# A change to a kernel

A Trainium2 kernel in Tile. Each change is traced through the code before it is run; then its result is given, and at the end why.

## The reference

~~~python
import numpy as np
import jax
import jax.numpy as jnp
def _softmax(x, axis=-1):
    return jax.nn.softmax(x, axis=axis)
def _gelu(x):
    return jax.nn.gelu(x, approximate=True)
def _silu(x):
    return jax.nn.silu(x)
def _sigmoid(x):
    return jax.nn.sigmoid(x)
def _layernorm(x, axis=-1, eps=1e-05):
    m = jnp.mean(x, axis=axis, keepdims=True)
    v = jnp.var(x, axis=axis, keepdims=True)
    return (x - m) / jnp.sqrt(v + eps)
def _scatter_add(tgt, idx, src, axis=0):
    return tgt.at[idx].add(src)
def _segment_sum(src, seg, n):
    return jax.ops.segment_sum(src, seg, n)
kernel_name = 'mk_cond_resid_d1_seqx_r4_8c6c49'
def setup_inputs(seed: int=0):
    np.random.seed(seed)
    _w = jnp.asarray
    def _rec_inputs():
        import jax
        import jax.numpy as jnp
        _rk = jax.random.key(seed)
        x = -0.0002928 + 1 * jax.random.normal(jax.random.fold_in(_rk, 1), (64, 64, 256), jnp.float32)
        _lenS = 64 - jax.random.randint(jax.random.fold_in(_rk, 7), (64,), 0, max(1, 64 // 4) + 1, jnp.int32)
        _lenS2 = 64 - jax.random.randint(jax.random.fold_in(_rk, 8), (64,), 0, max(1, 64 // 4) + 1, jnp.int32)
        cond_256 = -0.106481 + 1.03144 * jax.random.normal(jax.random.fold_in(_rk, 11), (64, 64), jnp.float32)
        return (x, cond_256)
    x, cond_256 = _rec_inputs()
    def _L0_cond_setup():
        import jax, jax.numpy as jnp
        import numpy as np
        TOP_K = 2
        EPS = 1e-06
        B, S, H, G, E, M = (2, 512, 256, 64, 8, 512)
        key = jax.random.key(seed)
        ks = jax.random.split(key, 16)
        s_h = 1.0 / np.sqrt(H)
        s_g = 1.0 / np.sqrt(G)
        s_m = 1.0 / np.sqrt(M)
        return {'x': jax.random.normal(ks[0], (B, S, H), jnp.float32), 'genre_embed': jax.random.normal(ks[1], (B, 1, G), jnp.float32), 'rms_w': jnp.ones((H,), jnp.float32), 'wg_W': jax.random.normal(ks[2], (H, E), jnp.float32) * s_h, 'wg_b': jnp.zeros((E,), jnp.float32), 'gg_W': jax.random.normal(ks[3], (G, E), jnp.float32) * s_g, 'gg_b': jnp.zeros((E,), jnp.float32), 'W1': jax.random.normal(ks[4], (E, H, M), jnp.float32) * s_h, 'b1': jnp.zeros((E, M), jnp.float32), 'W2': jax.random.normal(ks[5], (E, M, M), jnp.float32) * s_m, 'b2': jnp.zeros((E, M), jnp.float32), 'W3': jax.random.normal(ks[6], (E, M, H), jnp.float32) * s_m, 'b3': jnp.zeros((E, H), jnp.float32)}
    _L0_cond_all = _L0_cond_setup()
    _L0_cond_in = {k: v for k, v in _L0_cond_all.items() if k in ('rms_w', 'wg_W', 'wg_b', 'gg_W', 'gg_b', 'W1', 'b1', 'W2', 'b2', 'W3', 'b3')}
    del _L0_cond_all
    return {'x': x, 'cond_256': cond_256, 'L0_cond_rms_w': _L0_cond_in['rms_w'], 'L0_cond_wg_W': _L0_cond_in['wg_W'], 'L0_cond_wg_b': _L0_cond_in['wg_b'], 'L0_cond_gg_W': _L0_cond_in['gg_W'], 'L0_cond_gg_b': _L0_cond_in['gg_b'], 'L0_cond_W1': _L0_cond_in['W1'], 'L0_cond_b1': _L0_cond_in['b1'], 'L0_cond_W2': _L0_cond_in['W2'], 'L0_cond_b2': _L0_cond_in['b2'], 'L0_cond_W3': _L0_cond_in['W3'], 'L0_cond_b3': _L0_cond_in['b3']}
def reference(x, cond_256, L0_cond_rms_w, L0_cond_wg_W, L0_cond_wg_b, L0_cond_gg_W, L0_cond_gg_b, L0_cond_W1, L0_cond_b1, L0_cond_W2, L0_cond_b2, L0_cond_W3, L0_cond_b3):
    import jax
    import jax.numpy as jnp
    def _L0_cond_ref(x, genre_embed, rms_w, wg_W, wg_b, gg_W, gg_b, W1, b1, W2, b2, W3, b3):
        import jax, jax.numpy as jnp
        import numpy as np
        TOP_K = 2
        EPS = 1e-06
        E = W1.shape[0]
        var = jnp.mean(x * x, axis=-1, keepdims=True)
        xn = rms_w * (x * jax.lax.rsqrt(var + EPS))
        gate = xn @ wg_W + wg_b + (genre_embed @ gg_W + gg_b)
        gate_w = jax.nn.softmax(gate, axis=-1)
        topk_w, topk_i = jax.lax.top_k(gate_w, TOP_K)
        cw = jnp.sum(jax.nn.one_hot(topk_i, E, dtype=x.dtype) * topk_w[..., None], axis=-2)
        h1 = jax.nn.relu(jnp.einsum('bsh,ehm->bsem', x, W1) + b1)
        h2 = jax.nn.relu(jnp.einsum('bsem,emn->bsen', h1, W2) + b2)
        out_e = jnp.einsum('bsen,enh->bseh', h2, W3) + b3
        return jnp.einsum('bseh,bse->bsh', out_e, cw)
    x = x + _L0_cond_ref(x, cond_256[:, None, :], L0_cond_rms_w, L0_cond_wg_W, L0_cond_wg_b, L0_cond_gg_W, L0_cond_gg_b, L0_cond_W1, L0_cond_b1, L0_cond_W2, L0_cond_b2, L0_cond_W3, L0_cond_b3)
    return x
_drawn_inputs = setup_inputs
def setup_inputs(seed=0):
    import zlib
    import numpy as np
    out = dict(_drawn_inputs(seed))
    spreads = {'L0_cond_rms_w': (1.0, 0.2),
     'L0_cond_wg_b': (0.0, 0.1),
     'L0_cond_gg_b': (0.0, 0.1),
     'L0_cond_b1': (0.0, 0.32),
     'L0_cond_b2': (0.0, 0.1),
     'L0_cond_b3': (0.0, 0.1)}
    factors = {}
    for name, (base, spread) in spreads.items():
        noise = np.random.default_rng([zlib.crc32(name.encode()), seed]).standard_normal(out[name].shape)
        drawn = base * np.exp(spread * noise) if base else spread * noise
        out[name] = jnp.asarray(drawn.astype(out[name].dtype))
    for name, factor in factors.items():
        out[name] = (out[name] * factor).astype(out[name].dtype)
    return out
~~~

## The kernel

This version passes the check below.

~~~python
from contextlib import ExitStack
import concourse.bass as bass
import concourse.tile as tile
from concourse import mybir
from concourse.bass import ts
from concourse.masks import make_identity
from concourse._compat import with_exitstack
F32 = mybir.dt.float32
AF = mybir.ActivationFunctionType
ALU = mybir.AluOpType
AX = mybir.AxisListType
EPS = 1e-6
BIG = 3.0e38
@with_exitstack
def kernel_body(
    ctx: ExitStack,
    tc: tile.TileContext,
    x: bass.AP,
    cond: bass.AP,
    rms_w: bass.AP,
    wg_W: bass.AP,
    wg_b: bass.AP,
    gg_W: bass.AP,
    gg_b: bass.AP,
    W1: bass.AP,
    b1: bass.AP,
    W2: bass.AP,
    b2: bass.AP,
    W3: bass.AP,
    b3: bass.AP,
    out: bass.AP,
):
    nc = tc.nc
    P = 128
    B, S, H = x.shape
    G = cond.shape[1]
    E, _, M = W1.shape
    NT = B * S
    NI = NT // P
    TPB = 4
    NB = NI // TPB
    TB = TPB * P
    HC = H // P
    MC = M // P
    REP = P // B
    xr = x.rearrange("b s h -> (b s) h").rearrange("(p i) h -> p i h", p=P)
    outr = out.rearrange("b s h -> (b s) h").rearrange("(p i) h -> p i h", p=P)
    const = ctx.enter_context(tc.tile_pool(name="const", bufs=1))
    work = ctx.enter_context(tc.tile_pool(name="work", bufs=2))
    wpool = ctx.enter_context(tc.tile_pool(name="weights", bufs=2))
    hpool = ctx.enter_context(tc.tile_pool(name="hidden", bufs=3))
    ps_h = ctx.enter_context(tc.tile_pool(name="ps_h", bufs=4, space=bass.MemoryType.PSUM))
    ps_o = ctx.enter_context(tc.tile_pool(name="ps_o", bufs=2, space=bass.MemoryType.PSUM))
    ps_g = ctx.enter_context(tc.tile_pool(name="ps_g", bufs=1, space=bass.MemoryType.PSUM))
    ps_s = ctx.enter_context(tc.tile_pool(name="ps_s", bufs=1, space=bass.MemoryType.PSUM))
    vecs = const.tile([E * MC * 2 + HC, P], F32, name="vecs")
    nc.scalar.dma_start(vecs[0 : E * MC, :], b1.rearrange("e (c p) -> (e c) p", p=P))
    nc.scalar.dma_start(vecs[E * MC : 2 * E * MC, :], b2.rearrange("e (c p) -> (e c) p", p=P))
    nc.scalar.dma_start(vecs[2 * E * MC : 2 * E * MC + HC, :], rms_w.rearrange("(c p) -> c p", p=P))
    wg_sb = const.tile([P, HC, E], F32, name="wg_sb")
    nc.scalar.dma_start(wg_sb, wg_W.rearrange("(c p) e -> p c e", p=P))
    cond_sb = const.tile([B, G], F32, name="cond_sb")
    nc.scalar.dma_start(cond_sb, cond)
    gg_sb = const.tile([G + 2, E], F32, name="gg_sb")
    nc.scalar.dma_start(gg_sb[0:G, :], gg_W)
    nc.scalar.dma_start(gg_sb[G : G + 1, :], gg_b.unsqueeze(0))
    nc.scalar.dma_start(gg_sb[G + 1 : G + 2, :], wg_b.unsqueeze(0))
    b3_sb = const.tile([E, H], F32, name="b3_sb")
    nc.scalar.dma_start(b3_sb, b3)
    acc = []
    for j in range(NB):
        xt = const.tile([P, TPB, H], F32, tag=f"x{j}", name=f"x{j}")
        nc.sync.dma_start(xt, xr[:, ts(j, TPB), :])
        acc.append(xt)
    def load_weights(e):
        w1 = wpool.tile([P, HC, M], F32, tag="w1", name=f"w1_{e}")
        nc.sync.dma_start(w1, W1[e].rearrange("(c p) m -> p c m", p=P))
        w2 = wpool.tile([P, MC, M], F32, tag="w2", name=f"w2_{e}")
        nc.sync.dma_start(w2, W2[e].rearrange("(c p) n -> p c n", p=P))
        w3 = wpool.tile([P, MC, H], F32, tag="w3", name=f"w3_{e}")
        nc.sync.dma_start(w3, W3[e].rearrange("(c p) h -> p c h", p=P))
        return w1, w2, w3
    weights = {0: load_weights(0), 1: load_weights(1)}
    ident = const.tile([P, P], F32, name="ident")
    make_identity(nc, ident)
    rank = const.tile([P, E], F32, name="rank")
    for e in range(E):
        nc.gpsimd.memset(rank[:, e : e + 1], float(E - e))
    nv = 2 * E * MC + HC
    vps = ps_s.tile([P, nv], F32, tag="small", name="vps")
    nc.tensor.transpose(vps, vecs, ident[:nv, :nv])
    vT = const.tile([P, nv], F32, name="vT")
    nc.vector.tensor_copy(vT, vps)
    for c in range(HC):
        k = 2 * E * MC + c
        nc.vector.tensor_scalar(wg_sb[:, c, :], wg_sb[:, c, :], vT[:, k : k + 1], None, ALU.mult)
    cps = ps_s.tile([G, B], F32, tag="small", name="cps")
    nc.tensor.transpose(cps, cond_sb, ident[:B, :B])
    condT = const.tile([G + 2, B, REP], F32, name="condT")
    nc.vector.memset(condT[G : G + 2, :, :], 1.0)
    for r in range(REP):
        nc.vector.tensor_copy(condT[0:G, :, r], cps)
    gps = ps_s.tile([P, E], F32, tag="small", name="gps")
    nc.tensor.matmul(
        gps, lhsT=condT.rearrange("g b r -> g (b r)"), rhs=gg_sb, start=True, stop=True
    )
    ggate = const.tile([P, E], F32, name="ggate")
    nc.vector.tensor_copy(ggate, gps)
    xT = []
    ss = const.tile([P, NI], F32, name="ss")
    gate_ps = ps_g.tile([P, NI, E], F32, name="gate_ps")
    for j in range(NB):
        xTj = const.tile([P, HC, TB], F32, tag=f"xT{j}", name=f"xT{j}")
        for c in range(HC):
            tp = ps_h.tile([P, TB], F32, tag="ph", name=f"tp{j}_{c}")
            for k in range(TPB):
                nc.tensor.transpose(tp[:, ts(k, P)], acc[j][:, k, ts(c, P)], ident)
            nc.vector.tensor_copy(xTj[:, c, :], tp)
        for k in range(TPB):
            i = j * TPB + k
            sq = work.tile([P, H], F32, tag="sq", name=f"sq{i}")
            nc.scalar.activation(sq, acc[j][:, k, :], AF.Square, accum_out=ss[:, i : i + 1])
            for c in range(HC):
                nc.tensor.matmul(
                    gate_ps[:, i, :],
                    lhsT=xTj[:, c, ts(k, P)],
                    rhs=wg_sb[:, c, :],
                    start=(c == 0),
                    stop=(c == HC - 1),
                )
        xT.append(xTj)
    cw = const.tile([P, NI, E], F32, name="cw")
    def routing():
        def t2(name):
            return const.tile([P, NI], F32, name=name)
        def t3(name):
            return const.tile([P, NI, E], F32, name=name)
        def over_e(t):
            return t.unsqueeze(2).to_broadcast([P, NI, E])
        def over_i(t):
            return t.unsqueeze(1).to_broadcast([P, NI, E])
        var = t2("var")
        nc.vector.tensor_scalar(var, ss, 1.0 / H, EPS, ALU.mult, ALU.add)
        root = t2("root")
        nc.scalar.activation(root, var, AF.Sqrt)
        y = t2("y")
        nc.vector.reciprocal(y, root)
        t = t2("t")
        nc.vector.tensor_tensor(t, var, y, ALU.mult)
        nc.vector.tensor_tensor(t, t, y, ALU.mult)
        nc.vector.tensor_scalar(t, t, -0.5, 1.5, ALU.mult, ALU.add)
        rstd = t2("rstd")
        nc.vector.tensor_tensor(rstd, y, t, ALU.mult)
        gate = t3("gate")
        nc.vector.tensor_tensor(gate, gate_ps, over_e(rstd), ALU.mult)
        nc.vector.tensor_tensor(gate, gate, over_i(ggate), ALU.add)
        m1 = t2("m1")
        nc.vector.tensor_reduce(m1, gate, AX.X, ALU.max)
        w = t3("w")
        nc.vector.tensor_tensor(w, gate, over_e(m1), ALU.subtract)
        nc.scalar.activation(w, w, AF.Exp)
        den = t2("den")
        nc.vector.tensor_reduce(den, w, AX.X, ALU.add)
        nc.vector.reciprocal(den, den)
        nc.vector.tensor_tensor(w, w, over_e(den), ALU.mult)
        def pick(g, m, name):
            sc = t3(f"sc{name}")
            nc.vector.tensor_tensor(sc, g, over_e(m), ALU.is_equal)
            nc.vector.tensor_tensor(sc, sc, over_i(rank), ALU.mult)
            top = t2(f"top{name}")
            nc.vector.tensor_reduce(top, sc, AX.X, ALU.max)
            nc.vector.tensor_tensor(sc, sc, over_e(top), ALU.is_equal)
            return sc
        oh1 = pick(gate, m1, "1")
        nc.vector.scalar_tensor_tensor(gate, oh1, -BIG, gate, ALU.mult, ALU.add)
        m2 = t2("m2")
        nc.vector.tensor_reduce(m2, gate, AX.X, ALU.max)
        oh2 = pick(gate, m2, "2")
        nc.vector.tensor_tensor(oh1, oh1, oh2, ALU.add)
        nc.vector.tensor_tensor(cw, w, oh1, ALU.mult)
    routing()
    def layer1(e, j):
        h1 = hpool.tile([P, MC, TB], F32, tag="h1", name=f"h1_{e}_{j}")
        for m in range(MC):
            ph = ps_h.tile([P, TB], F32, tag="ph", name=f"p1_{e}_{j}_{m}")
            for c in range(HC):
                nc.tensor.matmul(
                    ph,
                    lhsT=weights[e][0][:, c, ts(m, P)],
                    rhs=xT[j][:, c, :],
                    start=(c == 0),
                    stop=(c == HC - 1),
                )
            k = e * MC + m
            nc.scalar.activation(h1[:, m, :], ph, AF.Relu, bias=vT[:, k : k + 1])
        return h1
    def layer2(e, j, h1):
        h2 = hpool.tile([P, MC, TB], F32, tag="h2", name=f"h2_{e}_{j}")
        for n in range(MC):
            ph = ps_h.tile([P, TB], F32, tag="ph", name=f"p2_{e}_{j}_{n}")
            for m in range(MC):
                nc.tensor.matmul(
                    ph,
                    lhsT=weights[e][1][:, m, ts(n, P)],
                    rhs=h1[:, m, :],
                    start=(m == 0),
                    stop=(m == MC - 1),
                )
            k = E * MC + e * MC + n
            nc.scalar.activation(h2[:, n, :], ph, AF.Relu, bias=vT[:, k : k + 1])
        return h2
    def layer3(e, j, h2):
        for k in range(TPB):
            i = j * TPB + k
            po = ps_o.tile([P, H], F32, tag="po", name=f"po_{e}_{j}_{k}")
            for n in range(MC):
                nc.tensor.matmul(
                    po,
                    lhsT=h2[:, n, ts(k, P)],
                    rhs=weights[e][2][:, n, :],
                    start=(n == 0),
                    stop=(n == MC - 1),
                )
            a = acc[j][:, k, :]
            nc.vector.scalar_tensor_tensor(a, po, cw[:, i, e : e + 1], a, ALU.mult, ALU.add)
    def add_b3(j):
        tp = ps_s.tile([E, TB], F32, tag="small", name=f"cwp{j}")
        for k in range(TPB):
            nc.tensor.transpose(tp[:, ts(k, P)], cw[:, j * TPB + k, :], ident)
        cwT = work.tile([E, TB], F32, tag="cwT", name=f"cwT{j}")
        nc.vector.tensor_copy(cwT, tp)
        for k in range(TPB):
            po = ps_o.tile([P, H], F32, tag="po", name=f"pb_{j}_{k}")
            nc.tensor.matmul(po, lhsT=cwT[:, ts(k, P)], rhs=b3_sb, start=True, stop=True)
            a = acc[j][:, k, :]
            nc.vector.tensor_tensor(a, po, a, ALU.add)
    steps = [(e, j) for e in range(E) for j in range(NB)]
    h1s, h2s = {}, {}
    for s in range(len(steps) + 2):
        if s < len(steps):
            h1s[s] = layer1(*steps[s])
        if 1 <= s <= len(steps):
            h2s[s - 1] = layer2(*steps[s - 1], h1s.pop(s - 1))
        if s >= 2:
            e, j = steps[s - 2]
            if e == 0:
                add_b3(j)
            layer3(e, j, h2s.pop(s - 2))
            if j == NB - 1 and e + 2 < E:
                weights[e + 2] = load_weights(e + 2)
            if e == E - 1:
                nc.sync.dma_start(outr[:, ts(j, TPB), :], acc[j])
_INS = [
    "x", "cond_256", "L0_cond_rms_w", "L0_cond_wg_W", "L0_cond_wg_b", "L0_cond_gg_W", "L0_cond_gg_b",
    "L0_cond_W1", "L0_cond_b1", "L0_cond_W2", "L0_cond_b2", "L0_cond_W3", "L0_cond_b3",
]
_OUTS = [((64, 64, 256), "float32")]
def kernel(**inputs):
    import numpy as _np
    import concourse.bacc as _bacc
    import concourse.tile as _tile
    from concourse import mybir as _mybir
    from concourse.bass_utils import run_bass_kernel_spmd as _run
    nc = _bacc.Bacc("TRN2", target_bir_lowering=False, num_devices=1)
    arrays, args = {}, []
    for name in _INS:
        a = _np.ascontiguousarray(inputs[name])
        arrays[f"in_{name}_dram"] = a
        args.append(nc.dram_tensor(f"in_{name}_dram", a.shape, _mybir.dt.from_np(a.dtype), kind="ExternalInput").ap())
    for i, (shape, dtype) in enumerate(_OUTS):
        dt = _mybir.dt.from_np(_np.dtype(dtype))
        args.append(nc.dram_tensor(f"out_{i}_dram", shape, dt, kind="ExternalOutput").ap())
    with _tile.TileContext(nc) as tc:
        kernel_body(tc, *args)
    r = _run(nc, [arrays], core_ids=[0])
    got = tuple(r.results[0][f"out_{i}_dram"] for i in range(len(_OUTS)))
    return got[0]
~~~

## The check

Each version is built for the chip and then run in the instruction-level simulator with its race detector on. The run must end, and the outputs must be finite and agree with the reference within bounds. A version can fail by a data race, a semaphore race, a deadlock, NaN or inf, wrong values, a read of memory that it has not written, or a refusal by the build. The simulator fills memory that was never written with NaN and refuses most reads of bytes that still belong to an earlier tile. Tile gives a tile its slot at its first write; tiles of one tag take their slots in the order in which the code first writes them, while other ready work may be reordered; a deadlock over slots is found when the kernel is built.

## Change 1, to the kernel above

~~~diff
--- before.py
+++ after.py
@@ -6,6 +6,8 @@
 from concourse.masks import make_identity
 from concourse._compat import with_exitstack
 F32 = mybir.dt.float32
+F16 = mybir.dt.float16
+I32 = mybir.dt.int32
 AF = mybir.ActivationFunctionType
 ALU = mybir.AluOpType
 AX = mybir.AxisListType
@@ -31,6 +33,7 @@
     out: bass.AP,
 ):
     nc = tc.nc
+    V = nc.vector
     P = 128
     B, S, H = x.shape
     G = cond.shape[1]
@@ -38,218 +41,568 @@
     NT = B * S
     NI = NT // P
     TPB = 4
-    NB = NI // TPB
-    TB = TPB * P
+    NG = NI // TPB
     HC = H // P
     MC = M // P
     REP = P // B
-    xr = x.rearrange("b s h -> (b s) h").rearrange("(p i) h -> p i h", p=P)
-    outr = out.rearrange("b s h -> (b s) h").rearrange("(p i) h -> p i h", p=P)
+    TOPK = 2
+    NA = 8
+    GA = NA // TPB
+    NB = NI - NA
+    BT = 128
+    NPAIR = NT * TOPK
+    NREST = (NPAIR - TOPK * BT + E * (BT - 1)) // BT
+    NSURE = (NPAIR - E * BT) // BT
+    GC = 16
+    NCH = TOPK * NI // GC
+    xrows = x.rearrange("b s h -> (b s) h")
+    orows = out.rearrange("b s h -> (b s) h")
+    xr = xrows.rearrange("(p i) h -> p i h", p=P)
+    our = orows.rearrange("(p i) h -> p i h", p=P)
+    cwdA = tc.dram_tile([NT, E], F32, name="cwdA")
+    cwdR = tc.dram_tile([NT, E], F32, name="cwdR")
     const = ctx.enter_context(tc.tile_pool(name="const", bufs=1))
-    work = ctx.enter_context(tc.tile_pool(name="work", bufs=2))
-    wpool = ctx.enter_context(tc.tile_pool(name="weights", bufs=2))
-    hpool = ctx.enter_context(tc.tile_pool(name="hidden", bufs=3))
-    ps_h = ctx.enter_context(tc.tile_pool(name="ps_h", bufs=4, space=bass.MemoryType.PSUM))
-    ps_o = ctx.enter_context(tc.tile_pool(name="ps_o", bufs=2, space=bass.MemoryType.PSUM))
-    ps_g = ctx.enter_context(tc.tile_pool(name="ps_g", bufs=1, space=bass.MemoryType.PSUM))
-    ps_s = ctx.enter_context(tc.tile_pool(name="ps_s", bufs=1, space=bass.MemoryType.PSUM))
-    vecs = const.tile([E * MC * 2 + HC, P], F32, name="vecs")
-    nc.scalar.dma_start(vecs[0 : E * MC, :], b1.rearrange("e (c p) -> (e c) p", p=P))
-    nc.scalar.dma_start(vecs[E * MC : 2 * E * MC, :], b2.rearrange("e (c p) -> (e c) p", p=P))
-    nc.scalar.dma_start(vecs[2 * E * MC : 2 * E * MC + HC, :], rms_w.rearrange("(c p) -> c p", p=P))
-    wg_sb = const.tile([P, HC, E], F32, name="wg_sb")
-    nc.scalar.dma_start(wg_sb, wg_W.rearrange("(c p) e -> p c e", p=P))
+    wall = ctx.enter_context(tc.tile_pool(name="wall", bufs=1))
+    psum = ctx.enter_context(tc.tile_pool(name="psum", bufs=1, space=bass.MemoryType.PSUM))
+    PB = [psum.tile([P, 512], F32, tag=f"pb{k}", name=f"pb{k}") for k in range(8)]
+    def buf(pool, shape, name, dt=F32):
+        return pool.tile(shape, dt, tag=name, name=name)
+    rings = {}
+    def ring(pool, shape, tag, bufs, b, dt=F32):
+        if tag not in rings:
+            rings[tag] = [buf(pool, shape, f"{tag}_{k}", dt) for k in range(bufs)]
+        return rings[tag][b % bufs]
+    rwT = const.tile([P, HC], F32, name="rwT")
+    nc.scalar.dma_start(rwT, rms_w.rearrange("(c p) -> p c", p=P))
+    wg_in = const.tile([P, HC, E], F32, name="wg_in")
+    nc.scalar.dma_start(wg_in, wg_W.rearrange("(c p) e -> p c e", p=P))
     cond_sb = const.tile([B, G], F32, name="cond_sb")
     nc.scalar.dma_start(cond_sb, cond)
     gg_sb = const.tile([G + 2, E], F32, name="gg_sb")
     nc.scalar.dma_start(gg_sb[0:G, :], gg_W)
     nc.scalar.dma_start(gg_sb[G : G + 1, :], gg_b.unsqueeze(0))
     nc.scalar.dma_start(gg_sb[G + 1 : G + 2, :], wg_b.unsqueeze(0))
-    b3_sb = const.tile([E, H], F32, name="b3_sb")
-    nc.scalar.dma_start(b3_sb, b3)
-    acc = []
-    for j in range(NB):
-        xt = const.tile([P, TPB, H], F32, tag=f"x{j}", name=f"x{j}")
-        nc.sync.dma_start(xt, xr[:, ts(j, TPB), :])
-        acc.append(xt)
-    def load_weights(e):
-        w1 = wpool.tile([P, HC, M], F32, tag="w1", name=f"w1_{e}")
-        nc.sync.dma_start(w1, W1[e].rearrange("(c p) m -> p c m", p=P))
-        w2 = wpool.tile([P, MC, M], F32, tag="w2", name=f"w2_{e}")
-        nc.sync.dma_start(w2, W2[e].rearrange("(c p) n -> p c n", p=P))
-        w3 = wpool.tile([P, MC, H], F32, tag="w3", name=f"w3_{e}")
-        nc.sync.dma_start(w3, W3[e].rearrange("(c p) h -> p c h", p=P))
-        return w1, w2, w3
-    weights = {0: load_weights(0), 1: load_weights(1)}
+    vecs = const.tile([2 * E * MC, P], F32, name="vecs")
+    nc.scalar.dma_start(vecs[0 : E * MC, :], b1.rearrange("e (c p) -> (e c) p", p=P))
+    nc.scalar.dma_start(vecs[E * MC : 2 * E * MC, :], b2.rearrange("e (c p) -> (e c) p", p=P))
+    b3_sb = const.tile([P, E, H], F32, name="b3_sb")
+    w1a = wall.tile([P, E, HC, M], F32, name="w1a")
+    w2a = wall.tile([P, E, MC, M], F32, name="w2a")
+    w3a = wall.tile([P, E, MC, H], F32, name="w3a")
+    big = wall.tile([P, NG - GA, TPB, H], F32, name="big")
+    bigf = big.rearrange("p j k h -> p (j k h)")
+    hid = wall.tile([P, 4, MC, BT], F32, name="hid")
     ident = const.tile([P, P], F32, name="ident")
     make_identity(nc, ident)
+    ones = const.tile([P, P], F32, name="ones")
+    nc.gpsimd.memset(ones, 1.0)
     rank = const.tile([P, E], F32, name="rank")
-    for e in range(E):
-        nc.gpsimd.memset(rank[:, e : e + 1], float(E - e))
-    nv = 2 * E * MC + HC
-    vps = ps_s.tile([P, nv], F32, tag="small", name="vps")
-    nc.tensor.transpose(vps, vecs, ident[:nv, :nv])
-    vT = const.tile([P, nv], F32, name="vT")
-    nc.vector.tensor_copy(vT, vps)
+    nc.gpsimd.iota(rank, [[-1, E]], base=E, channel_multiplier=0, allow_small_or_imprecise_dtypes=True)
+    tri = const.tile([P, P], F32, name="tri")
+    nc.gpsimd.affine_select(
+        out=tri, in_=ones, pattern=[[1, P]], compare_op=ALU.is_gt, fill=0.0, base=0, channel_multiplier=-1
+    )
+    seg = const.tile([P, E, NB], F32, name="seg")
+    nc.gpsimd.memset(seg, 1.0)
+    nc.gpsimd.memset(seg[:, :, 0:1], 0.0)
+    segA = const.tile([P, E, NA], F32, name="segA")
+    nc.gpsimd.memset(segA, 1.0)
+    nc.gpsimd.memset(segA[:, :, 0:1], 0.0)
+    iotx = const.tile([P, P, GC], F16, name="iotx")
+    nc.gpsimd.iota(iotx, [[1, P], [0, GC]], base=0, channel_multiplier=0, allow_small_or_imprecise_dtypes=True)
+    iot = const.tile([P, NREST], F32, name="iot")
+    nc.gpsimd.iota(iot, [[1, NREST]], base=0, channel_multiplier=0, allow_small_or_imprecise_dtypes=True)
+    tokc = const.tile([P, NI], F32, name="tokc")
+    nc.gpsimd.iota(tokc, [[1, NI]], base=-NT // 2, channel_multiplier=NI, allow_small_or_imprecise_dtypes=True)
+    tokv = const.tile([P, NI], F32, name="tokv")
+    tok16 = const.tile([P, NI], F16, name="tok16")
+    idxA = const.tile([P, E], I32, name="idxA")
+    idxR = const.tile([P, NREST], I32, name="idxR")
+    ebt = const.tile([P, NREST], I32, name="ebt")
+    nex = const.tile([P, 1], I32, name="nex")
+    vT = const.tile([P, 2, E, MC], F32, name="vT")
+    xin = [big[:, j % (NG - GA)] for j in range(NG)]
+    def load_x(j):
+        nc.sync.dma_start(xin[j], xr[:, ts(j, TPB), :])
+    for j in range(NG - GA):
+        load_x(j)
+    def load_weights(e):
+        nc.sync.dma_start(w1a[:, e], W1[e].rearrange("(c p) m -> p c m", p=P))
+        nc.sync.dma_start(w2a[:, e], W2[e].rearrange("(c p) n -> p c n", p=P))
+        nc.sync.dma_start(w3a[:, e], W3[e].rearrange("(c p) h -> p c h", p=P))
+    load_weights(0)
+    load_weights(1)
+    fillA = nc.sync.dma_start(our[:, 0:NA, :], xr[:, 0:NA, :])
+    load_weights(2)
+    nc.sync.dma_start(b3_sb, b3.unsqueeze(0).to_broadcast([P, E, H]))
+    for e in range(3, E):
+        load_weights(e)
+    fillB = nc.sync.dma_start(our[:, NA:NI, :], xr[:, NA:NI, :])
+    gx = ctx.enter_context(tc.tile_pool(name="gx", bufs=1))
+    def t2(name, n, dt=F32):
+        return buf(gx, [P, n], name, dt)
+    def t3(name, n):
+        return buf(gx, [P, n, E], name)
+    def te(name, dt=F32):
+        return buf(gx, [P, E], name, dt)
+    cw8B = t3("cw8B", NI)
+    nc.gpsimd.memset(cw8B, 0.0)
+    nc.gpsimd.dma_start(cwdA.rearrange("(p i) e -> p i e", p=P)[:, NA:NI, :], cw8B[:, NA:NI, :])
+    warm = te("warm")
+    nc.scalar.activation(warm, ones[:, 0:E], AF.Sqrt)
+    wg_sb = gx.tile([P, HC, 32], F32, name="wg_sb")
+    V.memset(wg_sb, 0.0)
     for c in range(HC):
-        k = 2 * E * MC + c
-        nc.vector.tensor_scalar(wg_sb[:, c, :], wg_sb[:, c, :], vT[:, k : k + 1], None, ALU.mult)
-    cps = ps_s.tile([G, B], F32, tag="small", name="cps")
+        V.tensor_scalar(wg_sb[:, c, 0:E], wg_in[:, c, :], rwT[:, c : c + 1], None, ALU.mult)
+    V.tensor_scalar(tokv, tokc, 0.0, None, ALU.is_ge)
+    V.tensor_tensor(tokv, tokv, tokc, ALU.add)
+    V.tensor_copy(tok16, tokv)
+    cps = PB[6][0:G, 0:B]
     nc.tensor.transpose(cps, cond_sb, ident[:B, :B])
-    condT = const.tile([G + 2, B, REP], F32, name="condT")
-    nc.vector.memset(condT[G : G + 2, :, :], 1.0)
+    condT = gx.tile([G + 2, B, REP], F32, name="condT")
+    V.memset(condT[G : G + 2, :, :], 1.0)
     for r in range(REP):
-        nc.vector.tensor_copy(condT[0:G, :, r], cps)
-    gps = ps_s.tile([P, E], F32, tag="small", name="gps")
-    nc.tensor.matmul(
-        gps, lhsT=condT.rearrange("g b r -> g (b r)"), rhs=gg_sb, start=True, stop=True
-    )
-    ggate = const.tile([P, E], F32, name="ggate")
-    nc.vector.tensor_copy(ggate, gps)
-    xT = []
-    ss = const.tile([P, NI], F32, name="ss")
-    gate_ps = ps_g.tile([P, NI, E], F32, name="gate_ps")
-    for j in range(NB):
-        xTj = const.tile([P, HC, TB], F32, tag=f"xT{j}", name=f"xT{j}")
-        for c in range(HC):
-            tp = ps_h.tile([P, TB], F32, tag="ph", name=f"tp{j}_{c}")
-            for k in range(TPB):
-                nc.tensor.transpose(tp[:, ts(k, P)], acc[j][:, k, ts(c, P)], ident)
-            nc.vector.tensor_copy(xTj[:, c, :], tp)
-        for k in range(TPB):
-            i = j * TPB + k
-            sq = work.tile([P, H], F32, tag="sq", name=f"sq{i}")
-            nc.scalar.activation(sq, acc[j][:, k, :], AF.Square, accum_out=ss[:, i : i + 1])
+        V.tensor_copy(condT[0:G, :, r], cps)
+    gps = PB[6][:, 64 : 64 + E]
+    nc.tensor.matmul(gps, lhsT=condT.rearrange("g b r -> g (b r)"), rhs=gg_sb, start=True, stop=True)
+    ggate = gx.tile([P, E], F32, name="ggate")
+    V.tensor_copy(ggate, gps)
+    ss = gx.tile([P, NI], F32, name="ss")
+    graw = gx.tile([P, NI, E], F32, name="graw")
+    tps = [0]
+    def squares(i):
+        sq = ring(gx, [P, H], "sq", 1, i)
+        nc.scalar.activation(sq, xin[i // TPB][:, i % TPB, :], AF.Square, accum_out=ss[:, i : i + 1])
+    def gates(j0, nq, evacs):
+        gT_ps = PB[3]
+        for q in range(nq):
+            j = j0 + q
             for c in range(HC):
+                n = tps[0]
+                tps[0] += 1
+                tp = PB[n % 3]
+                for k in range(TPB):
+                    nc.tensor.transpose(tp[:, ts(k, P)], xin[j][:, k, ts(c, P)], ident)
+                xTc = hid[:, n % 2].rearrange("p c t -> p (c t)")
+                if evacs[c] == "V":
+                    V.tensor_copy(xTc, tp)
+                else:
+                    nc.scalar.copy(xTc, tp)
                 nc.tensor.matmul(
-                    gate_ps[:, i, :],
-                    lhsT=xTj[:, c, ts(k, P)],
-                    rhs=wg_sb[:, c, :],
+                    gT_ps[32 * q : 32 * q + 32, :],
+                    lhsT=wg_sb[:, c, :],
+                    rhs=xTc,
                     start=(c == 0),
                     stop=(c == HC - 1),
                 )
-        xT.append(xTj)
-    cw = const.tile([P, NI, E], F32, name="cw")
-    def routing():
-        def t2(name):
-            return const.tile([P, NI], F32, name=name)
-        def t3(name):
-            return const.tile([P, NI, E], F32, name=name)
+        R = 32 * nq
+        gT = ring(gx, [P, TPB * P], "gTs", 1, 0)
+        V.tensor_copy(gT[0:R, :], gT_ps[0:R, :])
+        gtp = PB[4][:, 0 : TPB * R].rearrange("p (k r) -> p k r", k=TPB)
+        for k in range(TPB):
+            nc.tensor.transpose(gtp[:, k], gT[0:R, ts(k, P)], ident[0:R, 0:R])
+        V.tensor_copy(
+            graw[:, j0 * TPB : (j0 + nq) * TPB, :].rearrange("p (q k) e -> p q k e", q=nq),
+            gtp.rearrange("p k (q e) -> p q k e", q=nq)[:, :, :, 0:E],
+        )
+    def route(i0, i1, z):
+        n = i1 - i0
+        W = n * E
         def over_e(t):
-            return t.unsqueeze(2).to_broadcast([P, NI, E])
+            return t.unsqueeze(2).to_broadcast([P, n, E])
         def over_i(t):
-            return t.unsqueeze(1).to_broadcast([P, NI, E])
-        var = t2("var")
-        nc.vector.tensor_scalar(var, ss, 1.0 / H, EPS, ALU.mult, ALU.add)
-        root = t2("root")
+            return t.unsqueeze(1).to_broadcast([P, n, E])
+        var, root, y, t, rstd = (t2(f"{a}{z}", n) for a in ("var", "root", "y", "t", "rstd"))
+        V.tensor_scalar(var, ss[:, i0:i1], 1.0 / H, EPS, ALU.mult, ALU.add)
         nc.scalar.activation(root, var, AF.Sqrt)
-        y = t2("y")
-        nc.vector.reciprocal(y, root)
-        t = t2("t")
-        nc.vector.tensor_tensor(t, var, y, ALU.mult)
-        nc.vector.tensor_tensor(t, t, y, ALU.mult)
-        nc.vector.tensor_scalar(t, t, -0.5, 1.5, ALU.mult, ALU.add)
-        rstd = t2("rstd")
-        nc.vector.tensor_tensor(rstd, y, t, ALU.mult)
-        gate = t3("gate")
-        nc.vector.tensor_tensor(gate, gate_ps, over_e(rstd), ALU.mult)
-        nc.vector.tensor_tensor(gate, gate, over_i(ggate), ALU.add)
-        m1 = t2("m1")
-        nc.vector.tensor_reduce(m1, gate, AX.X, ALU.max)
-        w = t3("w")
-        nc.vector.tensor_tensor(w, gate, over_e(m1), ALU.subtract)
+        V.reciprocal(y, root)
+        V.tensor_tensor(t, var, y, ALU.mult)
+        V.tensor_tensor(t, t, y, ALU.mult)
+        V.tensor_scalar(t, t, -0.5, 1.5, ALU.mult, ALU.add)
+        V.tensor_tensor(rstd, y, t, ALU.mult)
+        yield 7 * n
+        gate = t3(f"gate{z}", n)
+        V.tensor_tensor(gate, graw[:, i0:i1, :], over_e(rstd), ALU.mult)
+        yield W
+        V.tensor_tensor(gate, gate, over_i(ggate), ALU.add)
+        yield W
+        m1, m2, top = (t2(f"{a}{z}", n) for a in ("m1", "m2", "top"))
+        V.tensor_reduce(m1, gate, AX.X, ALU.max)
+        yield W
+        w = t3(f"w{z}", n)
+        nc.gpsimd.tensor_tensor(w, gate, over_e(m1), ALU.subtract)
         nc.scalar.activation(w, w, AF.Exp)
-        den = t2("den")
-        nc.vector.tensor_reduce(den, w, AX.X, ALU.add)
-        nc.vector.reciprocal(den, den)
-        nc.vector.tensor_tensor(w, w, over_e(den), ALU.mult)
-        def pick(g, m, name):
-            sc = t3(f"sc{name}")
-            nc.vector.tensor_tensor(sc, g, over_e(m), ALU.is_equal)
-            nc.vector.tensor_tensor(sc, sc, over_i(rank), ALU.mult)
-            top = t2(f"top{name}")
-            nc.vector.tensor_reduce(top, sc, AX.X, ALU.max)
-            nc.vector.tensor_tensor(sc, sc, over_e(top), ALU.is_equal)
-            return sc
-        oh1 = pick(gate, m1, "1")
-        nc.vector.scalar_tensor_tensor(gate, oh1, -BIG, gate, ALU.mult, ALU.add)
-        m2 = t2("m2")
-        nc.vector.tensor_reduce(m2, gate, AX.X, ALU.max)
-        oh2 = pick(gate, m2, "2")
-        nc.vector.tensor_tensor(oh1, oh1, oh2, ALU.add)
-        nc.vector.tensor_tensor(cw, w, oh1, ALU.mult)
-    routing()
-    def layer1(e, j):
-        h1 = hpool.tile([P, MC, TB], F32, tag="h1", name=f"h1_{e}_{j}")
+        def pick(g, m, sc):
+            V.tensor_tensor(sc, g, over_e(m), ALU.is_equal)
+            yield W
+            V.tensor_tensor(sc, sc, over_i(rank), ALU.mult)
+            yield W
+            V.tensor_reduce(top, sc, AX.X, ALU.max)
+            yield W
+            V.tensor_tensor(sc, sc, over_e(top), ALU.is_equal)
+            yield W
+        oh1, oh2 = t3(f"oh1{z}", n), t3(f"oh2{z}", n)
+        yield from pick(gate, m1, oh1)
+        left = t3(f"left{z}", n)
+        V.scalar_tensor_tensor(left, oh1, -BIG, gate, ALU.mult, ALU.add)
+        yield W
+        V.tensor_reduce(m2, left, AX.X, ALU.max)
+        yield W
+        yield from pick(left, m2, oh2)
+        mask, inc = buf(gx, [P, E, n], f"mask{z}"), buf(gx, [P, E, n], f"inc{z}")
+        V.tensor_tensor(mask.rearrange("p e i -> p i e"), oh1, oh2, ALU.add)
+        yield W
+        V.tensor_tensor_scan(
+            inc.rearrange("p e i -> p (e i)"),
+            (segA if n == NA else seg).rearrange("p e i -> p (e i)"),
+            mask.rearrange("p e i -> p (e i)"),
+            0.0,
+            ALU.mult,
+            ALU.add,
+        )
+        yield 2 * W
+        cnt = te(f"cnt{z}")
+        V.tensor_copy(cnt, inc[:, :, n - 1])
+        offp = PB[6][:, 128 : 128 + 2 * E].rearrange("p (a e) -> p a e", a=2)
+        nc.tensor.matmul(offp[:, 0, :], lhsT=tri, rhs=cnt, start=True, stop=True)
+        nc.tensor.matmul(offp[:, 1, :], lhsT=ones, rhs=cnt, start=True, stop=True)
+        off = buf(gx, [P, 2, E], f"off{z}")
+        V.tensor_copy(off, offp)
+        yield 100
+        def weights(cwd):
+            den, d2 = t2(f"den{z}", n), t2(f"d2{z}", n)
+            V.tensor_reduce(den, w, AX.X, ALU.add)
+            yield W
+            V.reciprocal(den, den)
+            V.tensor_tensor(d2, m2, m1, ALU.subtract)
+            nc.scalar.activation(d2, d2, AF.Exp)
+            V.tensor_tensor(d2, d2, den, ALU.mult)
+            yield 3 * n
+            cw8, cwt = cw8B if n == NB else t3("cw8A", n), w
+            c8 = cw8[:, NI - n : NI, :] if n == NB else cw8
+            nc.gpsimd.tensor_tensor(c8, oh1, over_e(den), ALU.mult)
+            nc.gpsimd.tensor_tensor(cwt, oh2, over_e(d2), ALU.mult)
+            nc.gpsimd.tensor_tensor(c8, c8, cwt, ALU.add)
+            routed[z + "cw"] = cw8
+        routed[z] = (oh1, oh2, inc, off, weights, gate, left)
+    routed = {}
+    def extract(dst, slots, oh, tmp):
+        V.tensor_tensor(tmp, slots, oh, ALU.mult)
+        yield oh.shape[1] * E
+        V.tensor_reduce(dst, tmp, AX.X, ALU.add)
+        yield oh.shape[1] * E
+    def tokens(idx, tab, z, n):
+        a, b = t2(f"ia{z}", n), t2(f"ib{z}", n)
+        V.tensor_scalar(a, tab, 0.0, -1.0, ALU.is_gt, ALU.mult)
+        V.scalar_tensor_tensor(a, tab, float(NT // 2), a, ALU.add, ALU.add)
+        V.tensor_scalar(b, tab, 0.0, float(NT), ALU.is_equal, ALU.mult)
+        V.tensor_tensor(idx, a, b, ALU.add)
+    for i in range(NA):
+        squares(i)
+    gates(0, GA, "VV")
+    for j in range(NG - GA, NG):
+        load_x(j)
+    for _ in route(0, NA, "A"):
+        pass
+    oh1A, oh2A, incA, offA, weightsA, slotA, tmpA = routed["A"]
+    V.scalar_tensor_tensor(
+        slotA,
+        incA.rearrange("p e i -> p i e"),
+        -1.0,
+        offA[:, 0, :].unsqueeze(1).to_broadcast([P, NA, E]),
+        ALU.add,
+        ALU.add,
+    )
+    rkA = buf(gx, [P, TOPK, NA], "rkA")
+    lo16A = t2("lo16A", GC, F16)
+    mvA = buf(gx, [P, GC, E], "mvA", F16)
+    for k, oh in enumerate((oh1A, oh2A)):
+        for _ in extract(rkA[:, k, :], slotA, oh, tmpA):
+            pass
+    V.tensor_copy(lo16A, rkA.rearrange("p k i -> p (k i)"))
+    ohA = hid[:, 2:4].rearrange("p a c t -> p (a c t)").bitcast(F16).rearrange("p (r g) -> p r g", g=GC)
+    V.tensor_tensor(ohA, iotx, lo16A.unsqueeze(1).to_broadcast([P, P, GC]), ALU.is_equal)
+    for k, oh in enumerate((oh1A, oh2A)):
+        V.tensor_tensor(mvA[:, ts(k, NA), :], oh, tokv[:, 0:NA].unsqueeze(2).to_broadcast([P, NA, E]), ALU.mult)
+    tabA = PB[7][:, 0:E]
+    for g in range(GC):
+        nc.tensor.matmul(tabA, lhsT=ohA[:, :, g], rhs=mvA[:, g, :], start=(g == 0), stop=(g == GC - 1))
+    tokens(idxA, tabA, "A", E)
+    for _ in weightsA(cwdA):
+        pass
+    nc.gpsimd.dma_start(cwdA.rearrange("(p i) e -> p i e", p=P)[:, 0:NA, :], routed["Acw"])
+    vps = PB[6][:, 256 : 256 + 2 * E * MC]
+    nc.tensor.transpose(vps, vecs, ident[: 2 * E * MC, : 2 * E * MC])
+    V.tensor_copy(vT.rearrange("p l e c -> p (l e c)"), vps)
+    gates(GA, 4, "AA")
+    for i in range(NA, NI):
+        squares(i)
+    gates(GA + 4, NG - GA - 4, "AA")
+    def rest():
+        yield from route(NA, NI, "B")
+        oh1B, oh2B, incB, offB, weightsB, slotB, tmpB = routed["B"]
+        more, mm, nbf, endb, base, offs = (te(a) for a in ("more", "mm", "nbf", "endb", "base", "offs"))
+        nb_i = te("nb_i", I32)
+        V.tensor_scalar(more, offA[:, 1, :], float(-BT), 0.0, ALU.add, ALU.max)
+        V.tensor_tensor(mm, more, offB[:, 1, :], ALU.add)
+        V.tensor_scalar(nb_i, mm, float(BT - 1), None, ALU.add)
+        V.tensor_scalar(nb_i, nb_i, BT.bit_length() - 1, None, ALU.arith_shift_right)
+        V.tensor_copy(nbf, nb_i)
+        V.tensor_tensor_scan(endb, ones[:, 0:E], nbf, 0.0, ALU.mult, ALU.add)
+        V.tensor_scalar(nex, endb[:, E - 1 : E], float(-NSURE), None, ALU.add)
+        V.tensor_tensor(base, endb, nbf, ALU.subtract)
+        V.tensor_scalar(base, base, float(BT), None, ALU.mult)
+        V.tensor_tensor(offs, base, more, ALU.add)
+        V.scalar_tensor_tensor(offs, offB[:, 0, :], -1.0, offs, ALU.add, ALU.add)
+        yield 700
+        V.tensor_tensor(
+            slotB, incB.rearrange("p e i -> p i e"), offs.unsqueeze(1).to_broadcast([P, NB, E]), ALU.add
+        )
+        yield NB * E
+        sl = buf(gx, [P, TOPK, NI], "sl")
+        low = t2("low", NA)
+        for k, (ohA_, ohB_) in enumerate(((oh1A, oh1B), (oh2A, oh2B))):
+            yield from extract(sl[:, k, NA:NI], slotB, ohB_, tmpB)
+            yield from extract(sl[:, k, 0:NA], base.unsqueeze(1).to_broadcast([P, NA, E]), ohA_, tmpA)
+            V.scalar_tensor_tensor(sl[:, k, 0:NA], rkA[:, k, :], float(-BT), sl[:, k, 0:NA], ALU.add, ALU.add)
+            V.tensor_scalar(low, rkA[:, k, :], float(BT), float(-4 * NPAIR), ALU.is_lt, ALU.mult)
+            V.tensor_tensor(sl[:, k, 0:NA], sl[:, k, 0:NA], low, ALU.add)
+            yield 300
+        slf = sl.rearrange("p k i -> p (k i)")
+        N2 = TOPK * NI
+        sli, sub = t2("sli", N2, I32), t2("sub", N2, I32)
+        lo16, hi16 = t2("lo16", N2, F16), t2("hi16", N2, F16)
+        V.tensor_copy(sli, slf)
+        V.tensor_scalar(sub, sli, P - 1, None, ALU.bitwise_and)
+        V.tensor_copy(lo16, sub)
+        V.tensor_scalar(sli, sli, P.bit_length() - 1, None, ALU.arith_shift_right)
+        V.tensor_copy(hi16, sli)
+        yield 500
+        tab = PB[7][:, 0:NREST]
+        LW, HW = P * GC // 2, NREST * GC // 2
+        for c in range(NCH):
+            cols = slice(c * GC, (c + 1) * GC)
+            b0 = (c % 2) * (LW + HW)
+            ohl = bigf[:, b0 : b0 + LW].bitcast(F16).rearrange("p (r g) -> p r g", g=GC)
+            ohh = bigf[:, b0 + LW : b0 + LW + HW].bitcast(F16).rearrange("p (t g) -> p t g", g=GC)
+            V.tensor_tensor(ohl, iotx, lo16[:, cols].unsqueeze(1).to_broadcast([P, P, GC]), ALU.is_equal)
+            yield P * GC // 2
+            V.tensor_tensor(
+                ohh, iotx[:, 0:NREST, :], hi16[:, cols].unsqueeze(1).to_broadcast([P, NREST, GC]), ALU.is_equal
+            )
+            yield NREST * GC // 2
+            i0 = c * GC % NI
+            V.tensor_tensor(
+                ohh, ohh, tok16[:, i0 : i0 + GC].unsqueeze(1).to_broadcast([P, NREST, GC]), ALU.mult
+            )
+            for g in range(GC):
+                nc.tensor.matmul(
+                    tab,
+                    lhsT=ohl[:, :, g],
+                    rhs=ohh[:, :, g],
+                    start=(c == 0 and g == 0),
+                    stop=(c == NCH - 1 and g == GC - 1),
+                )
+            yield NREST * GC // 2
+        tokens(idxR, tab, "R", NREST)
+        yield 600
+        ebf = t2("ebf", NREST)
+        ebc = rings["gTs"][0][:, 0 : NREST * (E - 1)].rearrange("p (t e) -> p t e", e=E - 1)
+        V.tensor_tensor(
+            ebc,
+            iot.unsqueeze(2).to_broadcast([P, NREST, E - 1]),
+            endb[:, 0 : E - 1].unsqueeze(1).to_broadcast([P, NREST, E - 1]),
+            ALU.is_ge,
+        )
+        yield 600
+        V.tensor_reduce(ebf, ebc, AX.X, ALU.add)
+        V.tensor_copy(ebt, ebf)
+        yield 700
+        yield from weightsB(cwdR)
+        cw8 = routed["Bcw"]
+        nc.gpsimd.tensor_copy(cw8[:, 0:NA, :], routed["Acw"])
+        nc.gpsimd.dma_start(cwdR.rearrange("(p i) e -> p i e", p=P), cw8)
+    run = ctx.enter_context(tc.tile_pool(name="run", bufs=1))
+    ww, xT, h1s, h2s, ex, cgs = {}, {}, {}, {}, {}, {}
+    adds = []
+    def index(b):
+        return idxA[:, b : b + 1] if b < E else idxR[:, b - E : b - E + 1]
+    def gather(b):
+        g = ring(run, [P, H], "xg", 3, b)
+        cg = ring(run, [P, E], "cg", 4, b)
+        if b < 4:
+            nc.gpsimd.memset(cg, 0.0)
+        if b < 3:
+            nc.gpsimd.memset(g, 0.0)
+        for dst, src in ((g, xrows), (cg, (cwdA if b < E else cwdR)[:, :])):
+            nc.gpsimd.indirect_dma_start(
+                out=dst,
+                out_offset=None,
+                in_=src,
+                in_offset=bass.IndirectOffsetOnAxis(ap=index(b), axis=0),
+                bounds_check=NT - 1,
+                oob_is_err=False,
+            )
+        cgs[b] = cg
+    def transpose_x(b):
+        g = rings["xg"][b % 3]
+        tp = PB[4][:, 0 : HC * BT].rearrange("p (c t) -> p c t", c=HC)
+        for c in range(HC):
+            nc.tensor.transpose(tp[:, c, :], g[:, ts(c, P)], ident)
+        xTb = ring(run, [P, HC, BT], "xTb", 2, b)
+        V.tensor_copy(xTb, tp)
+        xT[b] = xTb
+    st1 = bigf[:, 0 : HC * M].rearrange("p (c m) -> p c m", c=HC)
+    st3 = bigf[:, HC * M : HC * M + MC * H].rearrange("p (c h) -> p c h", c=MC)
+    st2 = bigf[:, HC * M + MC * H :].rearrange("p (s c m) -> p s c m", s=2, c=MC)
+    def stage_1(b):
+        if b < E:
+            ww[b] = [w1a[:, b], vT[:, :, b, :], w2a[:, b], w3a[:, b]]
+            return
+        loads, (e,) = nc.values_load_multi_w_load_instructions(
+            ebt[0:1, b - E : b - E + 1],
+            engines=[mybir.EngineType.DVE],
+            min_val=0,
+            max_val=E - 1,
+            skip_runtime_bounds_check_because="a count of E - 1 comparisons",
+        )
+        for ld in loads:
+            tc.keep_in_program_order(ld)
+        e = ex[b] = bass.ds(e, 1)
+        w1 = st1
+        bb = ring(run, [P, 2, MC], "bb", 3, b)
+        V.tensor_copy(w1, w1a[:, e].rearrange("p e c m -> p (e c) m"))
+        V.tensor_copy(bb.unsqueeze(2), vT[:, :, e])
+        ww[b] = [w1, bb, None, None]
+    def stage_2(b):
+        if b < E:
+            return
+        w2 = st2[:, b % 2]
+        V.tensor_copy(w2, w2a[:, ex[b]].rearrange("p e c m -> p (e c) m"))
+        ww[b][2] = w2
+    def stage_3(b):
+        cg = cgs.pop(b)
+        bc = ring(run, [P, H], "bc", 2, b)
+        if b < E:
+            cw, b3e = cg[:, b : b + 1], b3_sb[:, b, :]
+        else:
+            e = ex.pop(b)
+            w3 = st3
+            V.tensor_copy(w3, w3a[:, e].rearrange("p e c m -> p (e c) m"))
+            ww[b][3] = w3
+            cw = ring(run, [P, 1], "cw", 3, b)
+            V.tensor_copy(cw, cg[:, e])
+            b3e = b3_sb[:, e].rearrange("p e h -> p (e h)")
+        V.tensor_scalar(bc, b3e, cw, None, ALU.mult)
+        ww[b] += [cw, bc]
+    def layer1(b):
+        w1, bb = ww[b][0:2]
+        xTb = xT.pop(b)
+        h1 = hid[:, b % 2]
         for m in range(MC):
-            ph = ps_h.tile([P, TB], F32, tag="ph", name=f"p1_{e}_{j}_{m}")
+            ph = PB[m][:, 0:BT]
             for c in range(HC):
                 nc.tensor.matmul(
-                    ph,
-                    lhsT=weights[e][0][:, c, ts(m, P)],
-                    rhs=xT[j][:, c, :],
-                    start=(c == 0),
-                    stop=(c == HC - 1),
+                    ph, lhsT=w1[:, c, ts(m, P)], rhs=xTb[:, c, :], start=(c == 0), stop=(c == HC - 1)
                 )
-            k = e * MC + m
-            nc.scalar.activation(h1[:, m, :], ph, AF.Relu, bias=vT[:, k : k + 1])
-        return h1
-    def layer2(e, j, h1):
-        h2 = hpool.tile([P, MC, TB], F32, tag="h2", name=f"h2_{e}_{j}")
+            nc.scalar.activation(h1[:, m, :], ph, AF.Relu, bias=bb[:, 0, m : m + 1])
+        h1s[b] = h1
+    def layer2(b):
+        _, bb, w2 = ww[b][0:3]
+        h1 = h1s.pop(b)
+        h2 = hid[:, 2 + b % 2]
         for n in range(MC):
-            ph = ps_h.tile([P, TB], F32, tag="ph", name=f"p2_{e}_{j}_{n}")
+            ph = PB[n][:, 0:BT]
             for m in range(MC):
                 nc.tensor.matmul(
-                    ph,
-                    lhsT=weights[e][1][:, m, ts(n, P)],
-                    rhs=h1[:, m, :],
-                    start=(m == 0),
-                    stop=(m == MC - 1),
+                    ph, lhsT=w2[:, m, ts(n, P)], rhs=h1[:, m, :], start=(m == 0), stop=(m == MC - 1)
                 )
-            k = E * MC + e * MC + n
-            nc.scalar.activation(h2[:, n, :], ph, AF.Relu, bias=vT[:, k : k + 1])
-        return h2
-    def layer3(e, j, h2):
-        for k in range(TPB):
-            i = j * TPB + k
-            po = ps_o.tile([P, H], F32, tag="po", name=f"po_{e}_{j}_{k}")
-            for n in range(MC):
-                nc.tensor.matmul(
-                    po,
-                    lhsT=h2[:, n, ts(k, P)],
-                    rhs=weights[e][2][:, n, :],
-                    start=(n == 0),
-                    stop=(n == MC - 1),
-                )
-            a = acc[j][:, k, :]
-            nc.vector.scalar_tensor_tensor(a, po, cw[:, i, e : e + 1], a, ALU.mult, ALU.add)
-    def add_b3(j):
-        tp = ps_s.tile([E, TB], F32, tag="small", name=f"cwp{j}")
-        for k in range(TPB):
-            nc.tensor.transpose(tp[:, ts(k, P)], cw[:, j * TPB + k, :], ident)
-        cwT = work.tile([E, TB], F32, tag="cwT", name=f"cwT{j}")
-        nc.vector.tensor_copy(cwT, tp)
-        for k in range(TPB):
-            po = ps_o.tile([P, H], F32, tag="po", name=f"pb_{j}_{k}")
-            nc.tensor.matmul(po, lhsT=cwT[:, ts(k, P)], rhs=b3_sb, start=True, stop=True)
-            a = acc[j][:, k, :]
-            nc.vector.tensor_tensor(a, po, a, ALU.add)
-    steps = [(e, j) for e in range(E) for j in range(NB)]
-    h1s, h2s = {}, {}
-    for s in range(len(steps) + 2):
-        if s < len(steps):
-            h1s[s] = layer1(*steps[s])
-        if 1 <= s <= len(steps):
-            h2s[s - 1] = layer2(*steps[s - 1], h1s.pop(s - 1))
+            nc.scalar.activation(h2[:, n, :], ph, AF.Relu, bias=bb[:, 1, n : n + 1])
+        h2s[b] = h2
+    def layer3(b):
+        w3, cw, bc = ww.pop(b)[3:6]
+        h2 = h2s.pop(b)
+        y = ring(run, [P, H], "y", 2, b)
+        po = PB[5][:, 0:H]
+        for n in range(MC):
+            nc.tensor.matmul(po, lhsT=h2[:, n, :], rhs=w3[:, n, :], start=(n == 0), stop=(n == MC - 1))
+        V.scalar_tensor_tensor(y, po, cw, bc, ALU.mult, ALU.add)
+        add = nc.gpsimd.indirect_dma_start(
+            out=orows,
+            out_offset=bass.IndirectOffsetOnAxis(ap=index(b), axis=0),
+            in_=y,
+            in_offset=None,
+            bounds_check=NT - 1,
+            oob_is_err=False,
+            compute_op=ALU.add,
+        )
+        if b < E:
+            tc.declare_no_dep(add.ins, fillB.ins, reason="the first E tiles hold tokens of the first part alone")
+        behind = [adds[-1]] if adds else [fillA]
+        if b == E:
+            behind.append(fillB)
+        for a in behind:
+            tc.add_manual_dep(
+                add.ins,
+                a.ins.name,
+                mybir.DependencyInfo(mybir.DependencyClass.Sync, mybir.DependencyReason.DATA),
+                reason="a token's row is read and written back",
+            )
+        adds.append(add)
+    def step(s, last):
+        if s + 2 < last:
+            gather(s + 2)
+        if s < last:
+            layer1(s)
+        if s + 1 < last:
+            transpose_x(s + 1)
+            stage_1(s + 1)
+        if 1 <= s <= last:
+            layer2(s - 1)
+        if s + 1 < last:
+            stage_2(s + 1)
         if s >= 2:
-            e, j = steps[s - 2]
-            if e == 0:
-                add_b3(j)
-            layer3(e, j, h2s.pop(s - 2))
-            if j == NB - 1 and e + 2 < E:
-                weights[e + 2] = load_weights(e + 2)
-            if e == E - 1:
-                nc.sync.dma_start(outr[:, ts(j, TPB), :], acc[j])
+            layer3(s - 2)
+        if 1 <= s <= last:
+            stage_3(s - 1)
+    gather(0)
+    stage_1(0)
+    gather(1)
+    transpose_x(0)
+    other = rest()
+    SURE = E + NSURE
+    CUT = SURE - 2
+    for s in range(E - 2):
+        step(s, SURE)
+        spent = 0
+        while spent < 4500:
+            cost = next(other, None)
+            if cost is None:
+                break
+            spent += cost + 80
+    for _ in other:
+        pass
+    ENGS = (mybir.EngineType.PE, mybir.EngineType.DVE, mybir.EngineType.Activation, mybir.EngineType.Pool)
+    nextra = nc.values_load(
+        nex[0:1, 0:1],
+        min_val=0,
+        max_val=NREST - NSURE,
+        skip_runtime_bounds_check_because="the tiles behind the first E are NSURE to NREST",
+    )
+    for s in range(E - 2, CUT):
+        if s == CUT - 1:
+            tc.switch_hint({e: nextra for e in ENGS}, NREST - NSURE + 1, "tail")
+        step(s, SURE)
+    kept = (ww, xT, h1s, h2s, ex, cgs)
+    state = [{k: list(v) if isinstance(v, list) else v for k, v in d.items()} for d in kept]
+    done = list(adds)
+    for k in tc.Switch(nextra, NREST - NSURE + 1, hint="tail"):
+        for d, old in zip(kept, state):
+            d.clear()
+            d.update({b: list(v) if isinstance(v, list) else v for b, v in old.items()})
+        adds[:] = done
+        for s in range(CUT, SURE + k + 2):
+            step(s, SURE + k)
 _INS = [
     "x", "cond_256", "L0_cond_rms_w", "L0_cond_wg_W", "L0_cond_wg_b", "L0_cond_gg_W", "L0_cond_gg_b",
     "L0_cond_W1", "L0_cond_b1", "L0_cond_W2", "L0_cond_b2", "L0_cond_W3", "L0_cond_b3",
~~~

### Trace

1. Hunks in order.
   - Header: adds `F16`, `I32` and `V`.
   - Constants: NT=4096, NI=32, NG=8, NA=8, GA=2, NB=24, BT=128, NREST=69, NSURE=56, GC=16, NCH=4.
   - DRAM tiles `cwdA` and `cwdR`.
   - Pools become const, wall, gx, run and psum; eight banks `PB`; hand-rotated `ring` buffers.
   - All weights become resident. `big` holds x, later one-hots, later staged weights. `hid` holds transposed x, one-hots, then h1/h2.
   - `gates`, `route`, `extract`, `tokens` and `rest` build the token tables.
   - `gather`, the `stage_*` helpers, `layer*` and `step` run tiles of 128 tokens. Results are added into `out` by indirect DMA, and `Switch` chooses the tail.

2. Space, in bytes per partition rounded up to 32. wall: 32768+65536+32768+24576+8192 = 163840. const: 17280, the largest being b3_sb 8192 and iotx 4096. gx: 17536. run: xg 3072, cg 128, xTb 2048, bb 96, bc 2048, cw 96, y 2048 = 9536. The total is 208192 against about 212800 (about 208 KiB, 224 KiB less 16 KiB, the figure the Trainium skill gives under "SBUF — State Buffer"). It fits with about 4600 left. PSUM is eight tiles of one bank each, exactly 8.

3. Tile counts. The first E tiles take min(cntA,128) pairs per expert, at least 256 and at most 1024 altogether. The rest is then between (8192-1024)/128 = 56 tiles and floor((7936+1016)/128) = 69. `nex` therefore lies in 0..13, matching its bounds.

4. Token tables. `tokc` runs -2048..2047, and adding `is_ge` removes zero, giving -2048..-1 and 1..2048, all exact in fp16. An empty slot has tab 0, so idx = 2048+4096 = 6144 > 4095: the gather leaves the buffer alone and the scatter skips the row. A slot holding token 2048 has tab 1, giving 1-1+2048 = 2048, correct. `tri[p,j]` is 1 for j>p, an exclusive prefix; the scan resets where `seg` is 0. A pairs with rank below 128 get -32768 in `sl`, so their high part matches no column. The tables are right.

5. PSUM. `gT_ps[32 * q : 32 * q + 32, :]` puts each q in its own quadrant of PB[3], and each q's c=0 and c=1 are adjacent. Does one `start` wipe another group? Zero regions are per bank × quadrant, as the Trainium skill says under "PSUM — Partial Sum Buffer", so the groups are separate. `tab` accumulates in PB[7], which no tile of the interleaved layers uses (they use PB[0]–PB[5]). GpSimd touches only SBUF operands. Each VectorE instruction has at most one PSUM tensor.

6. First writes. x groups 6 and 7 land in big[:, 0] and big[:, 1], issued after `gates(0, GA, "VV")` and the eight squares read those slots. `cg` and `xg` are memset for their first uses, b<4 and b<3. `cwdA` gets zeros in columns NA:NI and weights in 0:NA; `cwdR` is written whole before `gather(8)` at s=6. No unwritten byte is met here.

7. Does the read-modify-write into `out` race? Each add has a Sync dependency on the previous add; the first waits for `fillA`, and b==E waits also for `fillB`. The first E tiles index only tokens with i<8, and `fillB` writes i≥8, so the declared absence of a dependency names disjoint rows. Empty slots are out of bounds and skipped. That closes the race question.

8. Ring lifetimes, by the order inside `step(s)`: gather(s+2), layer1(s), transpose_x(s+1), stage_1(s+1), layer2(s-1), stage_2(s+1), layer3(s-2), stage_3(s-1).
   - st1 is rewritten by stage_1(s+1) after layer1(s) read it.
   - st2 slot (s+1)%2 is rewritten after layer2(s-1).
   - st3 is rewritten by stage_3(s-1) after layer3(s-2).
   - xg, 3 buffers: gather(s+2) replaces tile s-1, already transposed.
   - h1, h2, bb, bc and y all have their last read ahead of the overwrite.

9. `cg`, 4 buffers: `cg = ring(run, [P, E], "cg", 4, b)`. For dynamic tiles, `V.tensor_copy(cw, cg[:, e])` copies the weight out at stage_3(b), step b+1. At that time the newest gather is b+3, a different slot, so the copy is good. For b<E the line is `cw, b3e = cg[:, b : b + 1], b3_sb[:, b, :]`: no copy, only a view of the ring slot, and `ww[b] += [cw, bc]` carries that view to layer3(b) at step b+2. Is the slot still tile b's then?

10. Run with numbers. Before the loop: gather(0) to slot 0, gather(1) to slot 1. Step 0: gather(2) to slot 2. Step 1: gather(3) to slot 3; stage_3(0) computes `bc` from slot 0, still tile 0. Step 2 begins with gather(4): 4%4 = 0, and since b=4 has no memset, the indirect DMA writes tile 4's rows of `cwdA` into slot 0. Later in the same step layer3(0) executes `V.scalar_tensor_tensor(y, po, cw, bc, ALU.mult, ALU.add)` with cw = slot 0, column 0.

11. Could scheduling save it? The code writes gather(4) before layer3(0) on the same persistent tile, so the dependency tracked is layer3(0) reading what gather(4) wrote. It is enforced order, hence not a race. Each row then holds the weights of the token in tile 4, column 0: the weight of expert 0 for a token routed to expert 4, which is zero unless that token also chose expert 0. Rows in which gather(4) is out of bounds keep the old value.

12. Middle and last cases. Step 5: gather(7) fills slot 3 and layer3(3) reads it. Step 6: gather(8) fills slot 0 from `cwdR` and layer3(4) reads column 4 of those rows. Step 9: gather(11) fills slot 3 and layer3(7) reads column 7. So all eight first tiles, up to 1024 of the 8192 pairs, multiply their expert output by another token's weight, mostly 0. The bias part `bc` stays right. Everything is finite.

13. Remaining places. `stage_1` for b≥E begins at s=7, after `rest` is drained, so the one-hots in `big` are finished with. At `Switch`, the dictionaries and list are restored for each branch, and tiles SURE-2 onward use the copied `cw`. The lowering of `Switch`, `declare_no_dep` and the register loads is not printed.

14. Weighing: the sizes fit, banks and DRAM ordering hold, and no unwritten read was found. The `cg` view is overwritten in program order at step 2 and again for each of the first eight tiles, on every schedule. The rows of the first part lose most of an expert's weighted output, far more than rounding. The forecast is finite but wrong values.

Verdict before the run: it gives wrong values (chance of passing: 4 in 100).

### Result

The version gave wrong values.

~~~text
output 0 (64, 64, 256): relative error 9.404e-02 (under 2e-2 is asked for); farthest at (11, 38, 81): 0.24230772256851196 for -2.318281412124634
~~~

## Trying a fix

Steps 9 to 12 found it. Position (11, 38, 81) is token 11*64+38 = 742, column i = 742 mod 32 = 6, below NA, so a first-part token. A fifth `cg` buffer is needed, with its first-use memset.

~~~diff
--- before.py
+++ after.py
@@ -430,6 +430,6 @@
     def gather(b):
         g = ring(run, [P, H], "xg", 3, b)
-        cg = ring(run, [P, E], "cg", 4, b)
-        if b < 4:
+        cg = ring(run, [P, E], "cg", 5, b)
+        if b < 5:
             nc.gpsimd.memset(cg, 0.0)
         if b < 3:
~~~

With five buffers, gather(b+5) reuses tile b's slot at step b+3, after layer3(b) at step b+2. The memset for b<5 covers the fifth buffer, so rows skipped as out of bounds hold zero. The cost is 32 bytes per partition of about 4600 left. A second numeric fault hidden beneath this error is the remaining risk; the rest of the trace recounts consistently. Chance of passing: 94 in 100.

The patched version passed the check.

The run confirms that five buffers with the longer zero fill pass the simulator check; the patched version was not run on a chip. It cures the fault, keeps the pipeline order and the whole change, and gives up 32 bytes per partition. Skipped rows "hold zero" only at a slot's first fill: the memset stops at b = 4, so later they may keep an older tile's finite row. A copy in the `b < E` branch of `stage_3` would also serve.

## Why change 1 failed

The rule comes from the code: a hand-rotated ring must outlast its last reader in program order, and a view handed on unread counts as a reader. Tile enforces the written order, so a chip would compute the same wrong weights (not run). Before the change these reads were safe because `cw` was one `const` tile, written once in `routing()` and never refilled.

The trace in hindsight. Steps 9 and 10 decided it, and step 12 carried it correctly through tile 7. Recounted: 56 and 69 tiles, index 6144, about 4600 bytes left from the totals given, all correct. Step 11's claim that this is enforced order and no race is borne out by the message, which reports values alone. Step 13 set aside the unprinted lowering of `Switch`; the patched version keeps those `Switch` lines and passes, which settles that they build and that the one case of `Switch` the run took is right; the other cases were not run. No second fault showed.

To carry over. When a hand-rotated ring feeds a software pipeline, take the longest-lived view of a slot, including a branch that passes on the view where its sibling copies it, and check that the refill call comes after that last read within the step.
